# A change to a kernel

A Trainium2 kernel in raw Bass. Each change is traced through the code before it is run; then its result is given, and at the end why.

## The inputs

The reference program's inputs, by name, type and shape:

~~~text
x: float32 [6250, 256]
src: int32 [100000]
dst: int32 [100000]
L0_gnn_W_self: float32 [256, 256]
L0_gnn_W_neigh: float32 [256, 256]
L0_gnn_b: float32 [256]
L0_ffn_gamma: float32 [256]
L0_ffn_beta: float32 [256]
L0_ffn_Wr: float32 [256, 8]
L0_ffn_br: float32 [8]
L0_ffn_W1: float32 [8, 256, 512]
L0_ffn_b1: float32 [8, 512]
L0_ffn_W2: float32 [8, 512, 256]
L0_ffn_b2: float32 [8, 256]
~~~

## The kernel

This version passes the check below. Parts that the changes do not touch are left out, as marked.

~~~python
import math
from contextlib import ExitStack
import concourse.bass as bass
from concourse import mybir
P = 128
F32 = mybir.dt.float32
I32 = mybir.dt.int32
U32 = mybir.dt.uint32
ALU = mybir.AluOpType
ACT = mybir.ActivationFunctionType
AX = mybir.AxisListType
# ... lines 12 to 17 stand in the diff
AHEAD = 5
XF = 3
XP = 6
XR = 9
XW = 3
XY = 6
CONSTS = 16
EMPTY = 18
# ... lines 26 to 34 stand in the diff
MERGE_SEMS = 4
STAGE_BUFFERS = 3
FIRST_LIST = 8
LIST_STEP = 4
FINISH_GAP = (3.45, 3.18)
TILE_GAP = 1.75
BLOCK_STEPS = {"turn": (0, 0), "copy": (1, 0), "product": (2, 1), "x1": (3, 1), "root": (3, 1), "normal": (4, 2),
               "store": (4, 2), "second": (5, 2), "turn_normal": (5, 3), "copy_normal": (6, 3), "router": (7, 4),
               "choose": (8, 4), "shares": (8, 4), "place": (9, 5), "slots": (10, 5), "count": (11, 6), "list": (12, 6),
               "scatter": (13, 7)}
TILE_STEPS = {"turn": (0, 0), "copy": (1, 0), "hidden": (2, 1), "bias": (3, 1), "gelu": (3, 1), "result": (4, 2),
              "weigh": (5, 2), "store": (7, 4), "add": (9, 5)}
DENSE_STEPS = {"hidden": (0, 0), "bias": (1, 0), "gelu": (1, 0), "result": (2, 1), "sum": (3, 1)}
def plan(NB, NG, NE):
    done_at = []
    for n in range(NB - 1):
        g = int((NG * GT * P * math.sqrt((NB - 1 - n) / NB) - 1024) // (GT * P))
        done_at.append(NG - 1 - max(g, 0))
    done_at.append(NG - 1)
    late = NB - 5
    block_at = {step: [] for step in BLOCK_STEPS}
    for n in range(NB):
# ... lines 57 to 63 stand in the diff
                first = max(first, block_at["choose"][-1] + 1 - BLOCK_STEPS["product"][1])
        for step, at in BLOCK_STEPS.items():
            block_at[step].append(first + at[n >= late])
    placed = [n + 1 - sum(d <= n for d in DENSE_BLOCKS) for n in range(NB)]
    lists = []
    for n in [*range(FIRST_LIST, NB - 8, LIST_STEP), NB - 7, NB - 5]:
        lists.append((n, 2 * placed[n] - (NE - 1)))
    lists.append((NB - 3, 2 * placed[NB - 3] + NE * (P - 1) // P))
    runs, tight, list_of = [], [], []
    at = 0.0
    for d, n in enumerate(DENSE_BLOCKS):
        for e in range(NE):
            at = max(at + DENSE_GAP[FIRST_LIST + LIST_STEP <= n < late], block_at["copy_normal"][n] + 1)
            runs.append((at, False, NE * d + e))
    at = 0.0
    for c, (n, upto) in enumerate(lists):
        ready = max(block_at["scatter"][n], block_at["list"][n]) + 2
        for j in range(len(tight), upto):
# ... lines 82 to 84 left out
            at = max(at + (gap if tight[-1] else TILE_GAP), ready)
            list_of.append(c)
            runs.append((at + TILE_STEPS["hidden"][tight[-1]], True, j))
    for i in range(TILES_BEHIND):
        runs[i - TILES_BEHIND] = (NG + i, True, len(tight) - TILES_BEHIND + i)
    order = []
    dense_at = {step: [] for step in DENSE_STEPS}
    tile_at = {step: [] for step in TILE_STEPS}
    slot = 0
    for at, is_tile, i in sorted(runs):
        slot = max(slot + 1, math.ceil(at))
        order.append((is_tile, i))
        if is_tile:
            for step, off in TILE_STEPS.items():
                tile_at[step].append(slot - TILE_STEPS["hidden"][tight[i]] + off[tight[i]])
        else:
            for step, off in DENSE_STEPS.items():
                dense_at[step].append(slot + off[DENSE_BLOCKS[i // NE] >= late])
    tile_at["add"] = [max(tile_at["add"][:j + 1]) for j in range(len(tight))]
# ... lines 104 to 114 stand in the diff
    NP, D = x.shape
    NB = NP // P
    NT = src.shape[1]
    NG = NT // GT
    DK = D // P
    NE, _, H = w1.shape
    HK = H // P
    R = D + 1
    NJ_ALL = (2 * NP + NE * (P - 1)) // P
    CAP = 3 * SHARE
    FILLS = NE * SHARE // (2 * P)
    first_of = [sum(CHUNKS[:c]) for c in range(len(CHUNKS) + 1)]
    LC_N = len(CHUNKS)
    assert CAP >= NP + P and NE * SHARE % (2 * P) == 0
    assert first_of[-1] == NB and NG % GS == 0 and NJ_ALL <= P and DK == 2 and NE == 8
    done_at, block_at, dense_at, lists, tile_at, list_of, order, merges = plan(NB, NG, NE)
    NJ = len(list_of)
    EARLY = NE * len(DENSE_BLOCKS)
# ... lines 133 to 142 left out
    for step, of_tile in (("hidden", "hidden"), ("bias", "bias"), ("gelu", "gelu"), ("result", "result"), ("sum", "weigh")):
        slots_of = [tile_at[of_tile][i] if is_tile else dense_at[step][i] for is_tile, i in order]
        assert all(slots_of[i] < slots_of[i + 1] or order[i][0] and order[i + 1][0] and slots_of[i] == slots_of[i + 1]
                   for i in range(UNITS - 1))
    DENSE = max(block_at["router"][NB - 1], tile_at["hidden"][-1] + 1)
    END = max(tile_at["add"][-1] + 1, DENSE + NE + 1)
    table = nc.dram_tensor("feature_table", [NP, D], F32, kind="Internal").ap()
    expert_out = nc.dram_tensor("expert_out", [NE * CAP + EMPTY * P, D], F32, kind="Internal").ap()
    rows_tab = nc.dram_tensor("expert_rows", [NE * CAP + EMPTY * P, R], F32, kind="Internal").ap()
    def load_values(engine, row, most, **check):
        return nc.values_load_multi_w_load_instructions(row, engines=[engine], min_val=0, max_val=most, **check)[1]
    unchecked = {"skip_runtime_bounds_check_because": "worked out on the chip from node numbers, within these bounds"}
    with ExitStack() as ctx:
        def sb(name, shape, dt=F32):
            return ctx.enter_context(nc.sbuf_tensor(name, shape, dt))
        def sem(name):
# ... lines 159 to 164 stand in the diff
        behind = HK * NE * D
        w1_of = [heap[:, behind + s * DK * H:behind + (s + 1) * DK * H].rearrange("p (k h) -> p k h", k=DK) for s in range(XW)]
        behind += XW * DK * H
        hid = [heap[:, behind + s * H:behind + (s + 1) * H].rearrange("p (k t) -> p k t", k=HK) for s in range(2)]
        assert behind + 2 * H <= NB * D
        agg = sb("agg", [P, NB + 1, D + 1])
        ring = sb("ring", [P, GS * GT, D + 1])
# ... lines 172 to 179 stand in the diff
        bg_sb = sb("bg_sb", [P, D])
        wr_sb = sb("wr_sb", [P, DK, NE])
        br_sb = sb("br_sb", [P, NE])
# ... lines 183 to 187 left out
        ones = sb("ones", [P, P])
        iota = sb("iota", [P, P])
# ... lines 190 to 204 left out
        idx = sb("idx", [P, 1], I32)
        base_i = sb("base_i", [P, NG], I32)
        block_i = sb("block_i", [1, NG], I32)
# ... lines 208 to 214 stand in the diff
        n_missed = sb("n_missed", [P, 2])
        missed_i = sb("missed_i", [1, 1], I32)
        fine = sb("fine", [1, 2])
# ... lines 218 to 244 left out
        full_i = sb("full_i", [1, NE], I32)
        fresh = sb("fresh", [1, NE])
        upto = sb("upto", [1, NE + 1])
        given = sb("given", [1, NE])
        rest_upto = sb("rest_upto", [1, NE + 1])
        handed = sb("handed", [1, NE])
# ... lines 251 to 259 left out
        assert 2 * D + DK * P <= NT
        pair = [sb(f"pair{k}", [P, 2 * D]) for k in range(STAGE_BUFFERS - 1)]
        ring_flat = ring[:, :, :].rearrange("p a b -> p (a b)")
        merge_b = [dst_i[:, DK * P:DK * P + 2 * D].bitcast(F32), *(m[:, :] for m in pair)]
        merge_b += [ring_flat[:, k * 2 * D:(k + 1) * 2 * D] for k in range(GS * GT * (D + 1) // (2 * D))]
# ... lines 265 to 271 stand in the diff
        in_scratch = NT // D
        y_out = [inside[:, s * D:(s + 1) * D] for s in range(in_scratch)] + [sb(f"y_out{s}", [P, D]) for s in range(in_scratch, XY)]
        small_in, dst_in, src_in, w2_in = (sem(n) for n in ("small_in", "dst_in", "src_in", "w2_in"))
# ... lines 275 to 279 left out
        base_ready, ramp_products, miss_sum, miss_ready = (
            sem(n) for n in ("base_ready", "ramp_products", "miss_sum", "miss_ready"))
        chain = sem("chain")
        gathered = [sem(f"gathered{q}") for q in range(GS)]
        hot_ready, summed, copied, moved, added = (sem(n) for n in ("hot_ready", "summed", "copied", "moved", "added"))
# ... lines 285 to 287 left out
        class Pass:
            def __init__(self, name, planned):
# ... lines 290 to 292 left out
                def ring_of(n, depth):
                    return [sem(f"{name}_{n}{s}") for s in range(depth if planned else 1)]
# ... lines 295 to 350 left out
        LAST = NB - 1
        block = ctx.enter_context(nc.Block())
        def group_row(t, i):
            if GS <= t < RAW:
                return rows[2 * (t - GS) + i // 2][:, i % 2, :]
            return ring[:, (t if t < GS else t - RAW + GS) % GS * GT + i, :]
# ... lines 357 to 360 left out
        def routed_in(t, step):
            return [n for n in blocks_in(t, step) if n < LAST and n not in DENSE_BLOCKS]
        def tiles_in(t, step, ahead=0):
            return [j for j in range(NJ) if tile_at[step][j] - ahead == t]
        def early_in(t, step, ahead=0):
            return [u for u in range(EARLY) if dense_at[step][u] - ahead == t]
        def merges_in(t, ahead=0):
            return [i for i in range(STAGE_MERGES) if merges[i][2] - ahead == t]
        def merges_beside(e):
            return range(STAGE_MERGES + sum(MERGES_BESIDE[:e]), min(STAGE_MERGES + sum(MERGES_BESIDE[:e + 1]), len(merges)))
        def tiles_put(hold, S, count):
            if S.planned:
# ... lines 373 to 375 left out
                hold(S.y_put[0], 16 * count)
        def x1_of(S, n):
# ... lines 378 to 383 stand in the diff
        @block.sync
        def _(sp):
# ... lines 386 to 416 left out
            def store_merged(i):
                k = merge_buffer[i]
                sp.wait_ge(merged, i + 1)
                sp.dma_start(nodes(out, NB - 1 - merges[i][0]), merge_b[k][:, 0:D]).then_inc(x_in[k] if k < STAGE_BUFFERS else d_out, 16)
# ... lines 421 to 437 left out
            def store_dense(d):
                sp.wait_ge(d_sum, 2 * NE * (d + 1))
                sp.dma_start(nodes(out, NB - 1 - DENSE_BLOCKS[d]), x1_of(main, DENSE_BLOCKS[d])).then_inc(d_out, 16)
            def load_rows(S, j):
                s = S.slot(j, XR)
                hold(S.y_set, S.freed(j, XR))
                at, = load_values(mybir.EngineType.SP, list_i[0:1, bass.ds(j, 1), 1], NE * CAP + (EMPTY - 1) * P, **unchecked)
                sp.dma_start(row[s][:, :], rows_tab[bass.ds(at, P), :]).then_inc(S.row_in[s], 16)
# ... lines 446 to 450 left out
            def store_rows(S, j):
# ... lines 452 to 458 left out
                at, = load_values(mybir.EngineType.SP, list_i[0:1, bass.ds(j, 1), 1], NE * CAP + (EMPTY - 1) * P, **unchecked)
                sp.dma_start(expert_out[bass.ds(at, P), :], y_out[S.slot(j, XY)][:, :]).then_inc(S.y_put[S.slot(j, 2)], 16)
            load_nodes(main, 0, NB - 1)
            seen = -1
            for t in range(END):
                if t in range(1, 2 * HK, 2):
                    k = t // 2
                    sp.wait_ge(summed, t)
                    sp.dma_start(w2_sb[:, k, :, :], w2[:, k * P:(k + 1) * P, :].rearrange("e p d -> p e d")).then_inc(w2_in, 16)
                if t == 2 * HK + 1:
                    sp.wait_ge(summed, t)
# ... lines 470 to 492 left out
                for j in tiles_in(t, "turn", 2):
# ... lines 494 to 503 left out
            if DENSE_BLOCKS[-1] == LAST - 1:
                sp.wait_ge(added, NG)
# ... lines 506 to 508 left out
            sp.wait_ge(d_sum, 2 * (EARLY + NE))
# ... lines 510 to 512 left out
            sp.wait_ge(d_out, 16 * (len(DENSE_BLOCKS) + 1 + len([k for k in merge_buffer if k >= STAGE_BUFFERS])))
            sp.wait_ge(miss_ready, 1)
# ... lines 515 to 541 left out
        def _(pool):
# ... lines 543 to 549 left out
            pool.memset(ones[:, :], 1.0).then_inc(consts, 1)
            pool.iota(iota[:, :], [[1, P]], base=0, channel_multiplier=0, **precise).then_inc(consts, 1)
            pool.iota(iota_p[:, :], [[0, 1]], base=0, channel_multiplier=1, **precise).then_inc(consts, 1)
            pool.iota(caps[:, :], [[SHARE, NE + 1]], base=0, channel_multiplier=0, **precise).then_inc(consts, 1)
            pool.iota(rows_128[:, :], [[P, P]], base=0, channel_multiplier=0, **precise).then_inc(consts, 1)
# ... lines 555 to 561 left out
            pool.memset(handed[:, :], 0.0).then_inc(consts, 1)
            pool.memset(upto[:, :], 0.0).then_inc(consts, 1)
            pool.wait_ge(consts, 1)
            pool.affine_select(out=ident[:, :], in_=ones[:, :], compare_op=ALU.is_equal, fill=0.0,
                               base=0, pattern=[[-1, P]], channel_multiplier=1).then_inc(consts, 1)
            pool.affine_select(out=upper[:, :], in_=ones[:, :], compare_op=ALU.is_gt, fill=0.0,
                               base=0, pattern=[[1, P]], channel_multiplier=-1).then_inc(consts, 1)
            pool.memset(ring[:, :, D:D + 1], 1.0).then_inc(ring_ones, 1)
            for s in range(2 * (RAW - GS)):
                pool.memset(rows[s][:, :, D:D + 1], 1.0).then_inc(ring_ones, 1)
            def clear(lo, hi):
                for b in range(lo, hi):
                    pool.memset(agg[:, b, :], 0.0).then_inc(agg_zero, 1)
# ... lines 575 to 581 stand in the diff
                    k = g * GT + i
                    pool.indirect_dma_start(group_row(t, i)[:, 0:D], None, x if t < RAW else table,
                                            bass.IndirectOffsetOnAxis(src_sb[:, k:k + 1], 0)).then_inc(gathered[q], 16)
# ... lines 585 to 591 left out
            def take_rows(i):
                n, tiles, at = merges[i]
                k = merge_buffer[i]
                if k >= STAGE_BUFFERS:
                    pool.wait_ge(moved, NG)
# ... lines 597 to 606 left out
            pool.wait_ge(ring_ones, 1 + 2 * (RAW - GS))
# ... lines 608 to 622 left out
            pool.wait_ge(miss_ready, 1)
# ... lines 624 to 649 left out
        def _(act):
# ... lines 651 to 669 left out
            def raw_normal(t):
                act.wait_ge(stats_ready, LC_N + t + 1)
                for i in range(t * GT, (t + 1) * GT):
                    r = group_row(t, i - t * GT)[:, 0:D]
                    last = act.activation(r, r, ACT.Identity, bias=nmr[:, i:i + 1], scale=rstd[:, i:i + 1])
                last.then_inc(feat_ready, 1)
# ... lines 676 to 685 left out
                    raw_root_of(0)
                    raw_root_of(1)
            def copy_partial(t):
# ... lines 689 to 702 stand in the diff
                hold(S.produced, S.freed(n, 2))
                hold(S.sums_turned, n + 1)
                act.copy(sums_t[S.slot(n, 2)][:, :, :], sums_b[:, :].rearrange("p (k t) -> p k t", k=2 * DK)).then_inc(S.sums_copied, 1)
# ... lines 706 to 709 left out
            def second_row(S, n):
                s = S.slot(S.nth(n), XP)
                hold(S.normal, n + 1)
                act.copy(rows[s][:, 1, 0:D], rows[s][:, 0, 0:D]).then_inc(S.second, 1)
            def copy_normal(S, n):
                hold(S.routed, S.freed(n, 2))
                hold(S.normal_turned, n + 1)
                if S.planned and n == 0:
# ... lines 718 to 751 left out
            def dense_gelu(e):
                act.wait_ge(d_biased, e + 1)
                act.activation(hid[e % 2], hid[e % 2], ACT.Gelu).then_inc(d_gelu, 1)
                if e + XW < NE:
# ... lines 756 to 763 stand in the diff
                    if n < NB - 5:
                        copy_normal(main, n)
                for j in tiles_in(t, "copy"):
# ... lines 767 to 784 left out
            act.wait_ge(miss_ready, 1)
# ... lines 786 to 804 left out
        def _(pe):
# ... lines 806 to 817 left out
            for i in range(GT):
                last = pe.matmul(hidden_b[i * SPAN:(i + 1) * SPAN, 0:NG], ones[0:1, 0:SPAN], of_group[:, :, i], start=True, stop=True)
            last.then_inc(ramp_products, 1)
            pe.wait_ge(ring_ones, 1 + 2 * (RAW - GS))
            def turn(to, rows_of):
# ... lines 823 to 825 left out
            def group(t):
                q = t % GS
                pe.wait_ge(hot_ready, t + 1)
                if t < RAW:
                    pe.wait_ge(feat_ready, NB + t + 1)
                pe.wait_ge(gathered[q], 16 * GT * (t // GS + 1))
# ... lines 832 to 845 stand in the diff
                hold(S.normal_copied, issued["normal"] if S.planned else n)
                issued["sums"] += 1
# ... lines 848 to 854 stand in the diff
                    turn(sums_b[:, 0:D], sums_again)
                turn(sums_b[:, D:2 * D], ff[s]).then_inc(S.sums_turned, 1)
            def product(S, n):
# ... lines 858 to 860 left out
                hold(S.c_choose, max(5 * issued["router"] - 4, 0) if S.planned else 5 * n)
                issued["product"] += 1
                if S.planned and n == 0:
# ... lines 864 to 869 left out
            def turn_normal(S, n):
# ... lines 871 to 873 left out
                turn(sums_b, rows[S.slot(S.nth(n), XP)][:, 0, :]).then_inc(S.normal_turned, 1)
# ... lines 875 to 883 left out
            def place(S, n):
# ... lines 885 to 889 left out
                pe.matmul(small_b[:, D + 16:D + 16 + NE], ones[:, :], placed_so_far[:, :], start=False, stop=True).then_inc(S.placed, 1)
            def count(S, c, n):
# ... lines 892 to 895 left out
                pe.matmul(small_b[0:1, D + 32:D + 32 + NE], ones[:, 0:1], placed_so_far[:, :], start=True, stop=True).then_inc(S.counted, 1)
            def turn_row(S, j):
                hold(S.row_in[S.slot(j, XR)], 16 * S.use(j, XR))
                hold(S.row_copied, S.freed(j, 1))
                turn(turned_b, row[S.slot(j, XR)]).then_inc(S.row_turned, 1)
# ... lines 901 to 939 left out
            def dense_hidden(e):
# ... lines 941 to 947 left out
                for c in range(HK):
                    for k in range(DK):
                        last = pe.matmul(dense_hidden_b[e % 2][:, c * P:(c + 1) * P], w1_of[w][:, k, c * P:(c + 1) * P],
                                         normal_t[LAST % 2][:, k, :], start=(k == 0), stop=(k == DK - 1))
                last.then_inc(d_hidden, 1)
            def dense_result(e):
# ... lines 954 to 956 left out
                if e >= 2:
                    pe.wait_ge(d_sum, 2 * (EARLY + e - 1))
                for k in range(HK):
                    last = pe.matmul(dense_result_b[e % 2][:, 0:D], hid[e % 2][:, k, :], w2_sb[:, k, e, :],
# ... lines 961 to 968 stand in the diff
                    turn_row(main, j)
                for u in early_in(t, "hidden"):
                    if u % NE == 0:
                        pe.wait_ge(main.normal_copied, DENSE_BLOCKS[u // NE] + 1)
# ... lines 973 to 978 left out
                for n in routed_in(t, "place"):
                    place(main, n)
# ... lines 981 to 993 left out
                    early_result(u)
                for j in tiles_in(t, "result"):
# ... lines 996 to 1006 stand in the diff
                pe.wait_ge(ring_ones, 2 + 2 * (RAW - GS))
                with pe.Fori(0, NT) as t:
                    pe.wait_ge(m_gathered, 16 * (t + 1))
                    pe.sem_inc(gate_pe, 1)
                    with pe.Fori(0, NB) as w:
                        pe.wait_ge(m_hot, NB * t + w + 1)
                        pe.wait_ge(m_add, NB * t + w + 2)
                        pe.matmul(bank[0][:, 0:D + 1], onehot[:, 0, 0, :], ring[:, 0, :],
# ... lines 1015 to 1035 left out
        def _(dve):
# ... lines 1037 to 1043 left out
            def link(ins):
                links[0] += 1
                ins.then_inc(chain, 1)
                dve.wait_ge(chain, links[0])
# ... lines 1048 to 1067 left out
            def raw_moments(t):
                lo, hi = t * GT, (t + 1) * GT
                dve.wait_ge(feat_ready, hi)
                dve.wait_ge(gathered[t % GS], 16 * GT * (t // GS + 1))
# ... lines 1072 to 1078 left out
            for c in range(LC_N):
# ... lines 1080 to 1086 left out
                link(dve.reciprocal(rstd[:, lo:hi], rstd[:, lo:hi]))
                dve.scalar_tensor_tensor(out=nmr[:, lo:hi], in0=mv[:, lo:hi, 0], scalar=-1.0, in1=rstd[:, lo:hi],
                                         op0=ALU.mult, op1=ALU.mult).then_inc(stats_ready, 1)
            def raw_scales(t):
                lo, hi = t * GT, (t + 1) * GT
                dve.wait_ge(root_ready, LC_N + t + 1)
                link(dve.reciprocal(rstd[:, lo:hi], rstd[:, lo:hi]))
                dve.scalar_tensor_tensor(out=nmr[:, lo:hi], in0=mv[:, lo:hi, 0], scalar=-1.0, in1=rstd[:, lo:hi],
                                         op0=ALU.mult, op1=ALU.mult).then_inc(stats_ready, 1)
# ... lines 1096 to 1105 stand in the diff
            link(dve.tensor_scalar(idx[:, :], idx[:, :], SPAN - 1, None, ALU.bitwise_and))
            link(dve.tensor_copy(in_span[:, :], idx[:, :]))
            link(dve.tensor_scalar(place_i, hidden_b[:, 0:NG], in_span[:, 0:1], None, ALU.add))
            link(dve.tensor_scalar(place_i, place_i, P - 1, None, ALU.bitwise_and))
            dve.tensor_copy(place[:, :], place_i)
            raw_scales(0)
            raw_scales(1)
            for h, of_half in ((0, product_b), (1, sums_b)):
                lo, hi = h * (NT // 2), (h + 1) * (NT // 2)
                dve.tensor_copy(base_i[:, h * (NG // 2):(h + 1) * (NG // 2)],
                                of_half[:, 0:NT // 2].rearrange("p (g i) -> p g i", i=GT)[:, :, 0])
                last = dve.tensor_tensor(target[:, lo:hi], dst_i[:, lo:hi], of_half[:, 0:NT // 2], ALU.subtract)
            link(last)
# ... lines 1119 to 1128 left out
            def claims():
# ... lines 1130 to 1140 left out
                link(dve.scalar_tensor_tensor(out=n_missed[:, 0:1], in0=reached[:, 3:4], scalar=0.0, in1=n_missed[:, 0:1],
                                              op0=ALU.is_lt, op1=ALU.add))
                link(dve.tensor_reduce(fine[:, 0:1], down, AX.X, ALU.add))
                link(dve.tensor_tensor(n_missed[0:1, 0:1], n_missed[0:1, 0:1], fine[:, 0:1], ALU.add))
                for n in range(NB - 1):
                    f, g = NB - 1 - n, NG - 1 - done_at[n]
                    last = dve.tensor_copy(claim[:, f - 1:f], block_i[:, g:g + 1])
                link(last)
                link(dve.tensor_tensor(claim[:, :], claim[:, :], iota[0:1, 1:NB], ALU.is_ge))
                link(dve.tensor_reduce(fine[:, 1:2], claim[:, :], AX.X, ALU.add))
                dve.tensor_tensor(n_missed[0:1, 0:1], n_missed[0:1, 0:1], fine[:, 1:2], ALU.add).then_inc(miss_sum, 1)
            def add_sums(t, blk):
                g = NG - 1 - t
                dve.wait_ge(moved, t + 1)
                if t:
# ... lines 1156 to 1169 stand in the diff
                after(dve.reciprocal(ninv[s][:, :], ninv[s][:, :]))
                x0 = xf[S.slot(n, XF)][:, :]
                hold(S.node_in[S.slot(n, XF)], 32 * S.use(n, XF))
                if S.planned and n == 0:
                    dve.wait_ge(small_in, 16 * 7)
                after(dve.tensor_tensor(x0, x0, bg_sb[:, :], ALU.add))
            def x1_sums(S, n):
# ... lines 1177 to 1179 left out
                after(dve.scalar_tensor_tensor(out=xf[s][:, :], in0=product_b[:, D:2 * D], scalar=ninv[s2][:, 0:1], in1=xf[s][:, :],
                                               op0=ALU.mult, op1=ALU.add))
# ... lines 1182 to 1186 left out
            def normal(S, n):
# ... lines 1188 to 1193 left out
                if S.planned and n == 0:
                    dve.wait_ge(summed, RAW)
                if S.planned and n - 1 in DENSE_BLOCKS:
                    hold(S.normal_turned, n)
                dve.tensor_scalar(rows[p][:, 0, 0:D], x1, nmv[s2][:, 0:1], nscale[s2][:, 0:1],
                                  ALU.subtract, ALU.mult).then_inc(S.normal, 1)
            def choose(S, n):
# ... lines 1201 to 1207 left out
                dve.tensor_tensor(lead[s][:, :], top[s][:, 0:1], top[s][:, 1:2], ALU.subtract).then_inc(S.lead_set, 1)
# ... lines 1209 to 1213 left out
            def slots(S, n, b):
# ... lines 1215 to 1226 left out
                dve.scalar_tensor_tensor(out=rows[s][:, :, D], in0=signs[:, :], scalar=share[s2][:, 0:1], in1=half[:, :],
                                         op0=ALU.mult, op1=ALU.add).then_inc(S.rows_set, 1)
            def hand_out(S, c, first, upto_n, whole):
# ... lines 1230 to 1232 left out
                counts = small_b[0:1, D + 32:D + 32 + NE]
                if S.planned:
                    for i, m in enumerate((*(m for n, m in MERGE_CLAIMS), LAST_CLAIM)):
                        if m == lists[c][0]:
                            dve.tensor_copy(snap[:, i, :], counts)
                if whole:
                    dve.tensor_tensor(end_i[:, :], counts, caps[0:1, 0:NE], ALU.add)
                    after(dve.tensor_scalar(full_i[:, :], counts, float(P - 1), None, ALU.add))
                else:
                    after(dve.tensor_copy(full_i[:, :], counts))
                after(dve.tensor_scalar(full_i[:, :], full_i[:, :], 7, None, ALU.arith_shift_right))
                after(dve.tensor_tensor(fresh[:, :], full_i[:, :], handed[:, :], ALU.subtract))
                after(dve.tensor_scalar(given[:, :], fresh[:, :], -1.0, 0.0, ALU.add, ALU.max))
                after(dve.tensor_tensor_scan(upto[:, 1:], ones[0:1, 0:NE], given[:, :], 0.0, ALU.mult, ALU.add))
# ... lines 1247 to 1254 stand in the diff
                after(dve.tensor_tensor(fresh[:, :], rest_upto[:, 1:], rest_upto[:, 0:NE], ALU.subtract))
# ... lines 1256 to 1261 stand in the diff
                                               op0=ALU.mult, op1=ALU.add))
                dve.tensor_tensor(tile_d[:, :], tile_0[:, 1:], tile_0[:, 0:NE], ALU.subtract)
                after(dve.tensor_tensor(reach[:, 0:k, :], iota[0:1, 0:k].unsqueeze(2).broadcast_to([1, k, NE]),
                                        upto[:, 1:].unsqueeze(1).broadcast_to([1, k, NE]), ALU.is_ge))
                after(dve.tensor_reduce(list_f[:, 0, 0:k], reach[:, 0:k, :], AX.X, ALU.add))
                dve.tensor_scalar(list_i[:, first:upto_n, 0], list_f[:, 0, 0:k], float(NE - 1), None, ALU.min)
                after(dve.tensor_tensor(reach[:, 0:k, :], reach[:, 0:k, :], tile_d[:, :].unsqueeze(1).broadcast_to([1, k, NE]), ALU.mult))
                after(dve.tensor_reduce(list_f[:, 1, 0:k], reach[:, 0:k, :], AX.X, ALU.add))
                after(dve.scalar_tensor_tensor(out=list_f[:, 1, 0:k], in0=rows_128[:, 0:k], scalar=tile_0[:, 0:1], in1=list_f[:, 1, 0:k],
                                               op0=ALU.add, op1=ALU.add))
                dve.tensor_scalar(list_i[:, first:upto_n, 1], list_f[:, 1, 0:k], float(NE * CAP + (EMPTY - 1) * P), None, ALU.min).then_inc(S.listed, 1)
            def merge_claim(k):
                link(dve.scalar_tensor_tensor(out=fresh[:, :], in0=handed[:, :], scalar=float(P), in1=snap[:, k, :],
                                              op0=ALU.mult, op1=ALU.is_lt))
                link(dve.tensor_reduce(late[:, k:k + 1], fresh[:, :], AX.X, ALU.add))
            def share_claim():
# ... lines 1278 to 1289 stand in the diff
                after = linker(halved, i, 1)
                dve.wait_ge(taken[i % MERGE_SEMS], 32 * (i // MERGE_SEMS + 1))
                after(dve.tensor_tensor(m[:, 0:D], m[:, 0:D], m[:, D:2 * D], ALU.add))
                dve.tensor_tensor(m[:, 0:D], m[:, 0:D], x1_of(main, merges[i][0]), ALU.add).then_inc(merged, 1)
            def expert(j):
                return load_values(mybir.EngineType.DVE, list_i[0:1, bass.ds(j, 1), 0], NE - 1, **unchecked)[0]
# ... lines 1296 to 1301 left out
            def weighted(S, j, e):
# ... lines 1303 to 1308 left out
                dve.tensor_scalar(y[:, :], y[:, :], row[S.slot(j, XR)][:, D:D + 1], None, ALU.mult).then_inc(S.y_set, 1)
# ... lines 1310 to 1320 left out
            def early_sum(u):
# ... lines 1322 to 1324 left out
                dve.scalar_tensor_tensor(out=y, in0=b2_sb[:, e, :], scalar=spread[1][:, e:e + 1], in1=y,
                                         op0=ALU.mult, op1=ALU.add).then_inc(d_sum, 1)
                dve.wait_ge(d_sum, 2 * u + 1)
                dve.wait_ge(main.result, unit_of_dense[u] + 1)
                dve.scalar_tensor_tensor(out=y, in0=result_b[:, 0:D], scalar=spread[1][:, e:e + 1], in1=y,
                                         op0=ALU.mult, op1=ALU.add).then_inc(d_sum, 1)
# ... lines 1331 to 1338 left out
            def dense_sum(e):
                y = x1_of(main, LAST)
                dve.wait_ge(d_sum, 2 * (EARLY + e))
                dve.scalar_tensor_tensor(out=y, in0=b2_sb[:, e, :], scalar=spread[1][:, e:e + 1], in1=y,
                                         op0=ALU.mult, op1=ALU.add).then_inc(d_sum, 1)
                dve.wait_ge(d_sum, 2 * (EARLY + e) + 1)
                dve.wait_ge(d_result, e + 1)
                dve.scalar_tensor_tensor(out=y, in0=dense_result_b[e % 2][:, 0:D], scalar=spread[1][:, e:e + 1], in1=y,
# ... lines 1347 to 1366 stand in the diff
                        one_hots(t + 2)
                    if t + 2 < RAW:
                        raw_scales(t + 2)
                if t == 3:
# ... lines 1371 to 1377 stand in the diff
                    if u == 0:
                        dve.wait_ge(w2_in, 16 * (HK + 2))
# ... lines 1380 to 1386 left out
                for n in blocks_in(t, "list"):
                    if n in list_at:
                        c = list_at[n]
                        hand_out(main, c, lists[c - 1][1] if c else 0, lists[c][1], c == len(lists) - 1)
# ... lines 1391 to 1398 left out
                for e in dense_in(t):
                    dense_bias(e)
                    if e == 0:
                        dense_shares(LAST, 3 * len(DENSE_BLOCKS))
# ... lines 1403 to 1407 left out
                    x1_sums(main, n)
                for u in early_in(t, "sum"):
# ... lines 1410 to 1421 stand in the diff
                    add_rows(i)
            for i in range(STAGE_MERGES + sum(MERGES_BESIDE), len(merges)):
                add_rows(i)
            n_miss = dve.value_load(missed_i[0:1, 0:1], min_val=0, max_val=2 * NT * P)
            with dve.If(n_miss > 0):
# ... lines 1427 to 1432 left out
                with dve.Fori(0, NT) as t:
                    with dve.Fori(0, NB) as w:
                        dve.wait_ge(m_sum, NB * t + w + 1)
                        dve.tensor_scalar(onehot[:, 0, 0, :], iota[:, :], target[:, bass.ds(t, 1)], None,
                                          ALU.is_equal).then_inc(m_hot, 1)
# ... lines 1438 to 1442 left out
                        dve.tensor_tensor(a, a, bank[0][:, 0:D + 1], ALU.add).then_inc(m_add, 1)
# ... lines 1444 to 1446 left out
                dve.memset(handed[:, :], 0.0).then_inc(edges_done, 1)
# ... lines 1448 to 1474 left out
def kernel(x, src, dst, L0_gnn_W_self, L0_gnn_W_neigh, L0_gnn_b, L0_ffn_gamma, L0_ffn_beta, L0_ffn_Wr, L0_ffn_br,
# ... lines 1476 to 1483 left out
    def columns(a, fill):
        whole = np.full(e_pad, fill, a.dtype)
# ... lines 1486 to 1506 left out
~~~

## The check

Each version is built for the chip and then run in the instruction-level simulator with its race detector on. The run must end, and the outputs must be finite and agree with the reference within bounds. A version can fail by a data race, a semaphore race, a deadlock, NaN or inf, wrong values, a read of memory that it has not written, or a refusal by the build. The simulator fills memory that was never written with NaN and refuses most reads of bytes that still belong to an earlier tile.

## Change 1, to the kernel above

~~~diff
--- before.py
+++ after.py
@@ -12,6 +12,8 @@
 EPS = 1e-5
 GT = 4
 GS = 4
+ROWS_AHEAD = 2
+NODE_HOTS = 6
 SPAN = P // GT
 LC = 7
 CHUNKS = (3, *[LC] * 6, 4)
@@ -26,9 +28,10 @@
 SHARE = 17 * P
 RAW = 6
 DENSE_BLOCKS = (0, 3, 6, 9, 18, 27, 47)
-DENSE_GAP = (1.25, 2.3)
+DENSE_GAP = (1.1, 2.3)
 MERGE_CLAIMS = ((28, 12), (32, 16), (36, 20), (40, 24), (44, 28))
 LAST_CLAIM = 40
+UNCLAIMED = 4
 MERGES_BESIDE = (3, 3, 3, 2, 2, 2, 2, 2)
 TILES_BEHIND = 2
 MERGE_BUFFERS = 15
@@ -57,7 +60,7 @@
         if n == NB - 1:
             first = NG + 1
         else:
-            first = max(done_at[n] + 2, AHEAD + math.ceil(FINISH_GAP[0] * min(n, FIRST_LIST + LIST_STEP) + FINISH_GAP[1] * max(n - FIRST_LIST - LIST_STEP, 0)), block_at["turn"][-1] + 3 if n else 0)
+            first = max(done_at[n] + 3, AHEAD + math.ceil(FINISH_GAP[0] * min(n, FIRST_LIST + LIST_STEP) + FINISH_GAP[1] * max(n - FIRST_LIST - LIST_STEP, 0)), block_at["turn"][-1] + 3 if n else 0)
         if n >= late:
             first = max(first, *(block_at[step][-1] - at[1] for step, at in BLOCK_STEPS.items()))
             if n == late:
@@ -104,11 +107,11 @@
     merges = []
     at = 0
     claimed = [(lists[[n for n, _ in lists].index(n)][1], upto) for n, upto in MERGE_CLAIMS]
-    for tiles, upto in (*claimed, (lists[-1][1] - NE, LAST_CLAIM), (lists[-1][1], NB - 3)):
+    for tiles, upto in (*claimed, (lists[-1][1] - UNCLAIMED, LAST_CLAIM), (lists[-1][1], NB - 3)):
         at = max(at, tile_at["add"][tiles - 1] + 4)
         for m in range(len(merges) and merges[-1][0] + 1, upto + 1):
             if m not in DENSE_BLOCKS:
-                merges.append((m, tiles, at if tiles < lists[-1][1] - NE and at < NG else None))
+                merges.append((m, tiles, at if tiles <= lists[-2][1] and at < NG else None))
                 at += 2
     return done_at, block_at, dense_at, lists, tile_at, list_of, order, merges
 def build(nc, x, src, dst, w_self, w_neigh, b_gnn, gamma, beta, w_r, b_r, w1, b1, w2, b2, out):
@@ -159,6 +162,7 @@
             return ctx.enter_context(nc.semaphore(name))
         bank = [ctx.enter_context(nc.psum_tensor(f"bank{i}", [P, 512], F32)) for i in range(8)]
         turned_b, hidden_b, result_b, sums_b, product_b, small_b = bank[2:8]
+        partial_b, moved_b = bank[0], bank[1]
         heap = sb("heap", [P, NB * D])
         xs = heap[:, :].rearrange("p (b d) -> p b d", b=NB)
         w2_sb = heap[:, 0:HK * NE * D].rearrange("p (k e d) -> p k e d", k=HK, e=NE)
@@ -172,8 +176,9 @@
         onehot = sb("onehot", [P, GS, GT, P])
         onehot_flat = onehot[:, :, :, :].rearrange("p a b c -> p (a b c)")
         tile_hot = [onehot_flat[:, q * P:(q + 1) * P].rearrange("p (i m) -> p i m", i=GT) for q in range(GS)]
-        node_hot = [onehot_flat[:, (GS + q) * P:(GS + q + 1) * P] for q in range(GS)]
-        partial = [onehot_flat[:, 2 * GS * P + s * (D + 1):2 * GS * P + (s + 1) * (D + 1)] for s in range(2)]
+        node_hot = [onehot_flat[:, (GS + q) * P:(GS + q + 1) * P] for q in range(NODE_HOTS)]
+        moving = (GS + NODE_HOTS) * P
+        partial = [onehot_flat[:, moving + s * (D + 1):moving + (s + 1) * (D + 1)] for s in range(2)]
         sums_again = onehot_flat[:, GT * P:GT * P + D]
         ws_sb = sb("ws_sb", [P, DK, D])
         wn_sb = sb("wn_sb", [P, DK, D])
@@ -208,7 +213,7 @@
         in_first = sb("in_first", [P, NG])
         in_second = sb("in_second", [P, NG])
         place_i = in_second[:, :].bitcast(I32)
-        place = onehot_flat[:, 2 * GS * P + 2 * (D + 1):2 * GS * P + 2 * (D + 1) + NG]
+        place = onehot_flat[:, moving + 2 * (D + 1):moving + 2 * (D + 1) + NG]
         in_span = sb("in_span", [P, 1])
         reached = sb("reached", [P, 4])
         tile_base = target[0:1, :]
@@ -265,7 +270,7 @@
         merge_b += [onehot_flat[:, k * 2 * D:(k + 1) * 2 * D] for k in range(MERGE_BUFFERS - len(merge_b))]
         again_b = merge_b[0]
         snap = sb("snap", [1, len(MERGE_CLAIMS) + 1, NE])
-        first_pass = sb("first_pass", [1, NE])
+        ahead_of_list = sb("ahead_of_list", [1, NE])
         late = sb("late", [1, len(MERGE_CLAIMS) + 4])
         row = [sb(f"row{s}", [P, R]) for s in range(XR)]
         row_t = [sb(f"row_t{s}", [P, DK, P]) for s in range(2)]
@@ -378,6 +383,10 @@
             return agg[:, NB - 1 - n, 0:D] if S.planned else agg[:, bass.ds(n, 1), 0:D].rearrange("p o d -> p (o d)")
         def slots_at(S, n):
             return slots_of[:, NB - 1 - n, :] if S.planned else slot_1[:, :]
+        def added_in(t):
+            return min(t + 2, NG)
+        def sums_by(t):
+            return sum(added_in(u) <= t for u in range(NG))
         def dense_in(t):
             return [e for e in range(NE) if DENSE + e == t]
         list_at = {n: c for c, (n, upto_n) in enumerate(lists)}
@@ -575,7 +584,7 @@
             def gather(t):
                 g, q = NG - 1 - t, t % GS
                 if t >= RAW:
-                    pool.wait_ge(summed, (t - GS if t - GS >= RAW else t - RAW) + 1)
+                    pool.wait_ge(summed, (t - ROWS_AHEAD if t - GS >= RAW else t - RAW) + 1)
                 if t >= GS:
                     pool.wait_ge(gathered[q], 16 * GT * (t // GS))
                 for i in range(GT):
@@ -689,14 +698,14 @@
                 act.wait_ge(summed, t + 1)
                 if t >= 2:
                     act.wait_ge(moved, t - 1)
-                act.copy(partial[t % 2], bank[0][:, 0:D + 1]).then_inc(copied, 1)
+                act.copy(partial[t % 2], partial_b[:, 0:D + 1]).then_inc(copied, 1)
             raw_normal(0)
             raw_normal(1)
             raw_root_of(2)
             raw_root_of(3)
             for t in range(RAW - 2):
+                raw_normal(t + 2)
                 copy_partial(t)
-                raw_normal(t + 2)
                 if t + 4 < RAW:
                     raw_root_of(t + 4)
             def copy_sums(S, n):
@@ -756,8 +765,8 @@
                     act.wait_ge(d_hidden, e + 1)
                     load_w1(e + XW)
             for t in range(END):
-                if RAW - 2 <= t < NG:
-                    copy_partial(t)
+                if RAW - 1 <= t <= NG:
+                    copy_partial(t - 1)
                 for n in blocks_in(t, "copy"):
                     copy_sums(main, n)
                 for n in blocks_in(t, "copy_normal"):
@@ -832,14 +841,14 @@
                 if t >= 1:
                     pe.wait_ge(copied, t)
                 for i in range(GT):
-                    last = pe.matmul(bank[0][i * SPAN:(i + 1) * SPAN, 0:D + 1], tile_hot[q][:, i, :], group_row(t, i),
+                    last = pe.matmul(partial_b[i * SPAN:(i + 1) * SPAN, 0:D + 1], tile_hot[q][:, i, :], group_row(t, i),
                                      start=True, stop=True)
                 last.then_inc(summed, 1)
             def move(t):
                 pe.wait_ge(copied, t + 1)
                 if t >= 1:
                     pe.wait_ge(added, t)
-                pe.matmul(bank[1][:, 0:D + 1], node_hot[t % GS], partial[t % 2], start=True, stop=True).then_inc(moved, 1)
+                pe.matmul(moved_b[:, 0:D + 1], node_hot[t % NODE_HOTS], partial[t % 2], start=True, stop=True).then_inc(moved, 1)
             issued = {"sums": 0, "normal": 0, "product": 0, "router": 0, "count": 0}
             def turn_sums(S, n, b):
                 s = S.slot(n, XF)
@@ -848,7 +857,8 @@
                 hold(S.node_in[s], 32 * S.use(n, XF))
                 hold(S.sums_copied, S.freed(n, 1))
                 if S.planned:
-                    pe.wait_ge(added, max(done_at[n] + 1, block_at["turn"][n] - 1))
+                    assert sums_by(block_at["turn"][n] - 1) > done_at[n]
+                    pe.wait_ge(added, sums_by(block_at["turn"][n] - 1))
                     turn(sums_b[:, 0:D], agg[:, b, 0:D])
                 else:
                     hold(S.sums_set, n + 1)
@@ -961,8 +971,8 @@
                                      start=(k == 0), stop=(k == HK - 1))
                 last.then_inc(d_result, 1)
             for t in range(END):
-                if t < NG:
-                    group(t)
+                if t == NG:
+                    move(NG - 1)
                 for n in blocks_in(t, "turn"):
                     turn_sums(main, n, NB - 1 - n)
                 for j in tiles_in(t, "turn"):
@@ -996,11 +1006,13 @@
                     if j == 0:
                         pe.wait_ge(w2_in, 16 * (HK + 2))
                     results(main, j)
+                if 1 <= t < NG:
+                    move(t - 1)
                 if t < NG:
-                    move(t)
+                    group(t)
                 if t == 3:
                     pe.wait_ge(miss_sum, 1)
-                    pe.matmul(small_b[0:1, 0:1], n_missed[:, 0:1], ones[:, 0:1], start=True, stop=True).then_inc(ramp_products, 1)
+                    pe.matmul(small_b[0:1, 2 * D - 1:2 * D], n_missed[:, 0:1], ones[:, 0:1], start=True, stop=True).then_inc(ramp_products, 1)
             pe.wait_ge(miss_ready, 1)
             n_miss = pe.value_load(missed_i[0:1, 0:1], min_val=0, max_val=2 * NT * P)
             with pe.If(n_miss > 0):
@@ -1096,10 +1108,12 @@
             def one_hots(t):
                 g, q = NG - 1 - t, t % GS
                 if t >= GS:
-                    dve.wait_ge(moved, t - GS + 1)
+                    dve.wait_ge(summed, t - GS + 1)
                 dve.tensor_tensor(tile_hot[q], iota[:, 0:SPAN].unsqueeze(1).broadcast_to([P, GT, SPAN]),
                                   target[:, g * GT:(g + 1) * GT].unsqueeze(2).broadcast_to([P, GT, SPAN]), ALU.is_equal)
-                dve.tensor_scalar(node_hot[q], iota[:, :], place[:, g:g + 1], None, ALU.is_equal).then_inc(hot_ready, 1)
+                if t >= NODE_HOTS:
+                    dve.wait_ge(moved, t - NODE_HOTS + 1)
+                dve.tensor_scalar(node_hot[t % NODE_HOTS], iota[:, :], place[:, g:g + 1], None, ALU.is_equal).then_inc(hot_ready, 1)
             dve.wait_ge(ramp_products, 1)
             dve.wait_ge(consts, CONSTS)
             link(dve.tensor_copy(idx[:, :], iota_p[:, :]))
@@ -1156,14 +1170,14 @@
                     dve.wait_ge(added, t)
                 for n, mask in ((0, in_first), (1, in_second)):
                     a = agg[:, bass.ds(blk + n, 1), :].rearrange("p o d -> p (o d)")
-                    last = dve.scalar_tensor_tensor(out=a, in0=bank[1][:, 0:D + 1], scalar=mask[:, g:g + 1],
+                    last = dve.scalar_tensor_tensor(out=a, in0=moved_b[:, 0:D + 1], scalar=mask[:, g:g + 1],
                                                     in1=a, op0=ALU.mult, op1=ALU.add)
                 last.then_inc(added, 1)
             def degrees(S, n, b):
                 s = S.slot(n, 2)
                 after = linker(S.c_degree, 3 * n, 3)
                 if S.planned:
-                    dve.wait_ge(added, min(block_at["turn"][n], NG))
+                    dve.wait_ge(added, sums_by(block_at["turn"][n]))
                 else:
                     dve.tensor_copy(sums_again, agg[:, bass.ds(b, 1), 0:D].rearrange("p o d -> p (o d)")).then_inc(S.sums_set, 1)
                 after(dve.tensor_scalar(ninv[s][:, :], agg[:, bass.ds(b, 1), D], 1.0, None, ALU.max))
@@ -1247,8 +1261,6 @@
                 after(dve.tensor_scalar(upto[:, 1:], upto[:, 1:], float(k), None, ALU.min))
                 dve.tensor_copy(rest_upto[:, 0:1], upto[:, NE:])
                 after(dve.tensor_tensor(given[:, :], upto[:, 1:], upto[:, 0:NE], ALU.subtract))
-                if S.planned and whole:
-                    dve.tensor_tensor(first_pass[:, :], handed[:, :], given[:, :], ALU.add)
                 after(dve.tensor_tensor(fresh[:, :], fresh[:, :], given[:, :], ALU.subtract))
                 after(dve.tensor_tensor_scan(rest_upto[:, 1:], ones[0:1, 0:NE], fresh[:, :], 0.0, ALU.mult, ALU.add))
                 after(dve.tensor_scalar(rest_upto[:, 1:], rest_upto[:, 1:], rest_upto[:, 0:1], float(k), ALU.add, ALU.min))
@@ -1256,6 +1268,8 @@
                 after(dve.tensor_tensor(given[:, :], given[:, :], fresh[:, :], ALU.add))
                 after(dve.tensor_tensor_scan(upto[:, 1:], ones[0:1, 0:NE], given[:, :], 0.0, ALU.mult, ALU.add))
                 after(dve.tensor_tensor(fresh[:, :], handed[:, :], upto[:, 0:NE], ALU.subtract))
+                if S.planned and whole:
+                    dve.tensor_copy(ahead_of_list[:, :], fresh[:, :])
                 dve.tensor_tensor(handed[:, :], fresh[:, :], upto[:, 1:], ALU.add)
                 dve.tensor_copy(tile_0[:, NE:], caps[0:1, NE:])
                 after(dve.scalar_tensor_tensor(out=tile_0[:, 0:NE], in0=fresh[:, :], scalar=float(P), in1=caps[0:1, 0:NE],
@@ -1278,12 +1292,13 @@
                 k = len(MERGE_CLAIMS)
                 link(dve.tensor_scalar(fresh[:, :], small_b[0:1, D + 32:D + 32 + NE], float(SHARE - P), None, ALU.is_gt))
                 link(dve.tensor_reduce(late[:, k:k + 1], fresh[:, :], AX.X, ALU.add))
-                link(dve.scalar_tensor_tensor(out=fresh[:, :], in0=first_pass[:, :], scalar=float(P), in1=snap[:, k, :],
-                                              op0=ALU.mult, op1=ALU.is_lt))
-                dve.tensor_scalar(late[:, k + 2:k + 3], rest_upto[:, 0:1], float(lists[-1][1] - lists[-2][1] - NE), None, ALU.is_gt)
+                link(dve.tensor_scalar(full_i[:, :], snap[:, k, :], float(P - 1), None, ALU.add))
+                link(dve.tensor_scalar(full_i[:, :], full_i[:, :], 7, None, ALU.arith_shift_right))
+                link(dve.tensor_tensor(fresh[:, :], full_i[:, :], ahead_of_list[:, :], ALU.subtract))
+                link(dve.tensor_scalar(fresh[:, :], fresh[:, :], float(lists[-1][1] - UNCLAIMED - lists[-2][1]), None, ALU.is_gt))
                 link(dve.tensor_reduce(late[:, k + 1:k + 2], fresh[:, :], AX.X, ALU.add))
-                link(dve.tensor_reduce(late[:, k + 3:k + 4], late[:, 0:k + 3], AX.X, ALU.add))
-                dve.tensor_tensor(missed_i[:, :], late[:, k + 3:k + 4], n_missed[0:1, 1:2], ALU.add).then_inc(miss_ready, 1)
+                link(dve.tensor_reduce(late[:, k + 2:k + 3], late[:, 0:k + 2], AX.X, ALU.add))
+                dve.tensor_tensor(missed_i[:, :], late[:, k + 2:k + 3], n_missed[0:1, 1:2], ALU.add).then_inc(miss_ready, 1)
             def add_rows(i):
                 k = merge_buffer[i]
                 m = merge_b[k]
@@ -1347,20 +1362,20 @@
                                          op0=ALU.mult, op1=ALU.add).then_inc(d_sum, 1)
             def group_sums(t):
                 hold(main.sums_turned, len([n for n in range(LAST) if block_at["turn"][n] <= t]))
-                beside = [u for u in range(EARLY) if DENSE_BLOCKS[u // NE] == LAST - 1 and dense_at["sum"][u] < t]
+                beside = [u for u in range(EARLY) if DENSE_BLOCKS[u // NE] == LAST - 1 and dense_at["sum"][u] <= t]
                 if beside:
                     dve.wait_ge(d_sum, 2 * (beside[-1] + 1))
-                add_sums(t - 1, window_of.pop(t - 1))
+                add_sums(t - 2, window_of.pop(t - 2))
             of_tile, window_of = {}, {}
             for t in range(END):
-                if t == NG or RAW <= t < NG:
-                    group_sums(t)
+                if t == NG:
+                    group_sums(NG)
+                if t >= 2 and (t - 2) % GS == 0 and t - 2 < NG:
+                    g = NG - 1 - (t - 2)
+                    windows = load_values(mybir.EngineType.DVE, block_i[0:1, g - GS + 1:g + 1], NB - 1, **unchecked)
+                    for i in range(GS):
+                        window_of[t - 2 + i] = windows[GS - 1 - i]
                 if t < NG:
-                    if t % GS == 0:
-                        g = NG - 1 - t
-                        windows = load_values(mybir.EngineType.DVE, block_i[0:1, g - GS + 1:g + 1], NB - 1, **unchecked)
-                        for i in range(GS):
-                            window_of[t + i] = windows[GS - 1 - i]
                     if t + 2 < RAW:
                         raw_moments(t + 2)
                     if t + 2 < NG:
@@ -1371,7 +1386,7 @@
                     claims()
                 if t == 5:
                     dve.wait_ge(ramp_products, 2)
-                    link(dve.tensor_copy(n_missed[0:1, 1:2], small_b[0:1, 0:1]))
+                    link(dve.tensor_copy(n_missed[0:1, 1:2], small_b[0:1, 2 * D - 1:2 * D]))
                 for n in blocks_in(t, "normal"):
                     normal(main, n)
                 for u in early_in(t, "bias"):
@@ -1410,12 +1425,14 @@
                     if u % NE == 0:
                         dense_shares(DENSE_BLOCKS[u // NE], 3 * (u // NE))
                     if DENSE_BLOCKS[u // NE] == LAST - 1:
-                        dve.wait_ge(added, min(t, NG))
+                        dve.wait_ge(added, sums_by(t - 1))
                     early_sum(u)
                 for j in tiles_in(t, "weigh"):
                     weighted(main, j, of_tile.pop(j))
-                if 1 <= t < RAW:
+                if 2 <= t < NG:
                     group_sums(t)
+                if t == NG:
+                    group_sums(NG + 1)
                 for n in blocks_in(t, "turn"):
                     degrees(main, n, NB - 1 - n)
                 for i in merges_in(t):
~~~

### Trace

1. Hunks in order.
 - Constants: `ROWS_AHEAD = 2`, `NODE_HOTS = 6`, `UNCLAIMED = 4`; first `DENSE_GAP` 1.25 to 1.1.
 - `plan`: a block's `first` is `done_at[n] + 3`; merge thresholds use `UNCLAIMED`, staging uses `lists[-2][1]`.
 - `partial_b, moved_b` name banks 0 and 1.
 - `onehot_flat` is re-cut: six `node_hot`, `moving`, `partial`, `place`.
 - `first_pass` becomes `ahead_of_list` [1, NE].
 - `added_in`, `sums_by` are new.
 - Pool `gather` waits on `summed` for `t - ROWS_AHEAD`.
 - ACT: `raw_normal` before `copy_partial`; in the loop `copy_partial(t - 1)`.
 - PE: `move(t - 1)` then `group(t)` at the end of slot t, `move(NG-1)` at the top of slot NG; miss product goes to `small_b` column 2D-1.
 - DVE: `one_hots` waits split; `add_sums(t - 2)`; windows load two slots later; `degrees` and early sums wait on `sums_by`; hand-out and share claim rewritten.

2. Sizes. `sum(CHUNKS)` is 3+42+4 = 49, so NB = 49 and LAST = 48. `2 * D + DK * P <= NT` with DK = 2, D = 256 gives NT >= 768, so NG >= 192; NT is at most 1024 from the `of_half[:, 0:NT // 2]` read of one bank, so NG <= 256. `onehot_flat` has 4*4*128 = 2048 columns. `tile_hot` is 0..511, `node_hot` 512..1279, `moving` = 1280, two partials end at 1794, `place` ends at 1794+NG. NG <= 254 fits. NG itself is not printed; about 196 agrees with the schedule's constants.

3. Can a re-cut region be overwritten while in use? `tile_hot[t%4]` is rewritten after `summed >= t-3`, which is group t-4 complete, its last reader. `node_hot[t%6]` is rewritten after `moved >= t-5`, which is move t-6. `partial[t%2]` is rewritten after `moved >= t-1`, which is move t-2. The merge buffers that lie over ring and onehot wait `pool.wait_ge(moved, NG)`, which follows every group and move. `sums_again` overlaps `node_hot` only in the unplanned pass. All are closed by these waits.

4. Ring slots. For t >= 10 the slot `(t - RAW + GS) % GS` was last read by group t-4; `summed >= t-1` is stricter. For t = 6..9 the last reader is t-6 and the wait is `t - RAW + 1`. Memory is safe. A stricter wait could stall Pool, but gather(t) waits only on group t-2, which needs gather t-2, issued earlier on Pool. Pool's own slot order is left out.

5. PSUM handover. Group t waits `copied >= t`, so ACT has finished with `partial_b`. Move t waits `copied >= t+1` and `added >= t`, so DVE has finished with `moved_b`. Writer and reader never share a bank in time, which the Trainium skill's PSUM page on bank collisions requires.

6. First trips, for a deadlock. DVE slot 0: moments(2), one_hots(2), scales(2), which needs root(2), issued by ACT before its loop. ACT then runs raw_normal(2), copy_partial(0), root(4). PE slot 0 runs group(0), slot 1 move(0) and group(1). DVE slot 2 runs moments(4), one_hots(4) (summed 1), scales(4) (root 4), then add 0 (moved 1). DVE slot 3 needs root(5), which ACT issues after copy_partial(1), itself needing summed 2 only. PE move(1) needs added 1, from DVE slot 2. raw_normal(5) needs scales(5) in DVE slot 3. No cycle appears. ACT's prelude copies 0..3, and its loop copies 4 at t = 5 through NG-1 at t = NG: every index once.

7. Middle trip t = 50. ACT copies 49 after group 49 in PE slot 49. DVE adds 48 late in its slot, needing move 48 from PE slot 49. PE move 49 needs copied 50 and added 49, the latter being that same add 48. DVE's work before the add needs PE products printed before the move in the slot, not group 50. `one_hots(52)` needs summed 49 and moved 47. It proceeds.

8. Tail. At t = NG PE starts with move(NG-1), which needs added NG-1; DVE starts with `group_sums(NG)`, adding NG-2, whose move was in PE slot NG-1. Then `group_sums(NG + 1)` adds NG-1. Windows load at t = 2, 6, ..., NG-2, giving keys 0..NG-1, each popped once. Would `hold(main.sums_turned, ...)` at slot NG wait for a turn PE issues after move(NG-1)? That needs a block below LAST turning at NG or, for the second call, at NG + 1. For NG = 196, `done_at[47]` is 169 and it turns at 172. It does not happen.

9. `sums_by(t)` is t-1 below NG and NG from NG on. Turn at t waits t-2 adds, all from DVE slots before t; block 0: `done_at` 4, first 7, 5 > 4. `first >= done + 3` makes the assert hold; block 48 turns at NG+1 and sees NG. DVE's add in slot t waits for turns at or before t, so PE's read of `agg` is ordered against it. `degrees` waits t-1, and the add t-2 is issued earlier in the same slot.

10. `beside` now uses `<= t`. For 2 <= t < NG `group_sums(t)` stands after `early_sum`, so the waited count is already issued, and the early sum waits `sums_by(t-1)` = t-2 adds, all earlier. At slot NG the call stands first: would a block-47 sum at slot NG or NG+1 be waited for before its issue? Block 47's `copy_normal` is 172+3, so units start at 176, spaced 1.1, the eighth at 183.7. Even with a tile between every two, the last slot is about 192 and its sum 193. That is below 196, though the margin is narrow and the tile gap lines are left out.

11. Miss product. Column 511 is inside the 512-column bank; the write is at PE slot 3, the DVE read at slot 5 after `ramp_products` 2. `start=True` clears bits of the bank's first quadrant, but the first `place`, block 1's, comes at slot 19, so no open accumulation there is lost. Closed.

12. Hand-out. The removed and added lines are not under `after`, so its counts stay. `ahead_of_list` copies `fresh` after the `after` that wrote it, and later `after` waits on the same queue cover it before `share_claim`. `fresh` is handed minus list prefix, so `full - ahead_of_list` is the list position by which an expert's snapshot rows are complete; comparing with 85-71 = 14 is right. Can it flag too much? Expert 7 gives roughly total minus one or two, near 14, so a false flag is possible; that only leads to the second pass, which recomputes. `late[:, 0:k + 2]` reads columns 0..k-1 from `merge_claim`, k and k+1 from here; column k+2 is only the result. `full_i` is int32 with an arithmetic shift, as in the hand-out.

13. Merges. `claimed` thresholds reach at most tile 71, from block 44's list, so `tiles <= lists[-2][1]` stages the same set as `< 81`; the 85-tile merges get None and are not looked up by slot.

14. Weighing: every changed buffer has its wait, every index runs once, and the loops are acyclic in what is printed. The riskiest access is DVE's `agg` update in slot t against PE's turn, closed by `hold(main.sums_turned, ...)` and `pe.wait_ge(added, sums_by(block_at["turn"][n] - 1))`. The residual risk is the tail's `beside` wait and Pool's hidden order, either of which would be a deadlock. The forecast is a pass.

Verdict before the run: it passes the check (chance of passing: 77 in 100).

### Result

The version passed the check. It also gave the right result on a Trainium2 chip.

## Why change 1 passed

A near version failed with a data race:

~~~text
RaceCondition: Single-core race (core 0)
READ(expert_out) without proper synchronization with prior op WRITE(expert_out) that updates p_y_put0 to 688, but this READ only waited on p_y_put0 >= 672. Both are SDMA packets (numbered per (queue, engine) ring, over the whole run, in the order their producers registered them): prior is packets on HWDGE queue of SP (qSPDynamicHW) engines 0,1,2,3,4,5,6,7,8,9,10,11,12,13,14,15 (#564 on engine 0); current is packet #932 on SWDGE queue 0 (qPoolDynamic) engine 10: different DMA queues, and nothing but a waited semaphore orders packets across queues. Remedy: wait the earlier DMA's semaphore before [cut]
[cut]
~~~

From that version to this one (the hunks that bear on the fault; one other is left out):

~~~diff
--- before.py
+++ after.py
@@ -32,4 +32,5 @@
 MERGE_CLAIMS = ((28, 12), (32, 16), (36, 20), (40, 24), (44, 28))
 LAST_CLAIM = 40
+UNCLAIMED = 4
 MERGES_BESIDE = (3, 3, 3, 2, 2, 2, 2, 2)
 TILES_BEHIND = 2
@@ -107,9 +108,9 @@
     at = 0
     claimed = [(lists[[n for n, _ in lists].index(n)][1], upto) for n, upto in MERGE_CLAIMS]
-    for tiles, upto in (*claimed, (lists[-1][1] - NE, LAST_CLAIM), (lists[-1][1], NB - 3)):
+    for tiles, upto in (*claimed, (lists[-1][1] - UNCLAIMED, LAST_CLAIM), (lists[-1][1], NB - 3)):
         at = max(at, tile_at["add"][tiles - 1] + 4)
         for m in range(len(merges) and merges[-1][0] + 1, upto + 1):
             if m not in DENSE_BLOCKS:
-                merges.append((m, tiles, at if tiles < lists[-1][1] - NE and at < NG else None))
+                merges.append((m, tiles, at if tiles <= lists[-2][1] and at < NG else None))
                 at += 2
     return done_at, block_at, dense_at, lists, tile_at, list_of, order, merges
@@ -1261,6 +1262,4 @@
                 dve.tensor_copy(rest_upto[:, 0:1], upto[:, NE:])
                 after(dve.tensor_tensor(given[:, :], upto[:, 1:], upto[:, 0:NE], ALU.subtract))
-                if S.planned and whole:
-                    dve.tensor_tensor(first_pass[:, :], handed[:, :], given[:, :], ALU.add)
                 after(dve.tensor_tensor(fresh[:, :], fresh[:, :], given[:, :], ALU.subtract))
                 after(dve.tensor_tensor_scan(rest_upto[:, 1:], ones[0:1, 0:NE], fresh[:, :], 0.0, ALU.mult, ALU.add))
@@ -1270,4 +1269,6 @@
                 after(dve.tensor_tensor_scan(upto[:, 1:], ones[0:1, 0:NE], given[:, :], 0.0, ALU.mult, ALU.add))
                 after(dve.tensor_tensor(fresh[:, :], handed[:, :], upto[:, 0:NE], ALU.subtract))
+                if S.planned and whole:
+                    dve.tensor_copy(ahead_of_list[:, :], fresh[:, :])
                 dve.tensor_tensor(handed[:, :], fresh[:, :], upto[:, 1:], ALU.add)
                 dve.tensor_copy(tile_0[:, NE:], caps[0:1, NE:])
@@ -1292,10 +1293,11 @@
                 link(dve.tensor_scalar(fresh[:, :], small_b[0:1, D + 32:D + 32 + NE], float(SHARE - P), None, ALU.is_gt))
                 link(dve.tensor_reduce(late[:, k:k + 1], fresh[:, :], AX.X, ALU.add))
-                link(dve.scalar_tensor_tensor(out=fresh[:, :], in0=first_pass[:, :], scalar=float(P), in1=snap[:, k, :],
-                                              op0=ALU.mult, op1=ALU.is_lt))
-                dve.tensor_scalar(late[:, k + 2:k + 3], rest_upto[:, 0:1], float(lists[-1][1] - lists[-2][1] - NE), None, ALU.is_gt)
+                link(dve.tensor_scalar(full_i[:, :], snap[:, k, :], float(P - 1), None, ALU.add))
+                link(dve.tensor_scalar(full_i[:, :], full_i[:, :], 7, None, ALU.arith_shift_right))
+                link(dve.tensor_tensor(fresh[:, :], full_i[:, :], ahead_of_list[:, :], ALU.subtract))
+                link(dve.tensor_scalar(fresh[:, :], fresh[:, :], float(lists[-1][1] - UNCLAIMED - lists[-2][1]), None, ALU.is_gt))
                 link(dve.tensor_reduce(late[:, k + 1:k + 2], fresh[:, :], AX.X, ALU.add))
-                link(dve.tensor_reduce(late[:, k + 3:k + 4], late[:, 0:k + 3], AX.X, ALU.add))
-                dve.tensor_tensor(missed_i[:, :], late[:, k + 3:k + 4], n_missed[0:1, 1:2], ALU.add).then_inc(miss_ready, 1)
+                link(dve.tensor_reduce(late[:, k + 2:k + 3], late[:, 0:k + 2], AX.X, ALU.add))
+                dve.tensor_tensor(missed_i[:, :], late[:, k + 2:k + 3], n_missed[0:1, 1:2], ALU.add).then_inc(miss_ready, 1)
             def add_rows(i):
                 k = merge_buffer[i]
~~~

The tightest place is Pool's read of `expert_out` for merges up to `LAST_CLAIM`. The rule, from code and message: the read must wait for the stores of every tile holding those rows.

Recounted: `lists[-1][1]` is 89, `lists[-2][1]` is 71, so the near version's threshold was 81 tiles and this one's is 85. Stores alternate over two `y_put` semaphores. 688 is 43 stores on one of them, so the prior write is tile index 84, the 85th. Its read waited only for 672. Why 672 and not the 656 that 81 tiles would give is not derivable: `take_rows` and most of `tiles_put` are left out.

The near claim assumed that first-pass tiles fill the first ten places of the last list. The code then adds `fresh` into `given` and scans `upto` again, so the list runs expert by expert and a first-pass tile can stand near its end. From `ahead_of_list` the claim now works out the true list position and checks it against 85 - 71 = 14, and waiting for 85 tiles needs 43 stores on that semaphore, 688.

The first kernel has the same `first_pass` lines and threshold; the printed lines do not show what protected it, likely its different schedule. The chip run gave the right result; no chip run of the near version is shown.

The trace in hindsight. Steps 12 and 13 came nearest: the true list position, 14, and 85 tiles. Step 14 named `agg` against the turn as riskiest; the near run points to `expert_out`.

Step 4, "waits only on group t-2": `gather` also has `pool.wait_ge(gathered[q], 16 * GT * (t // GS))`, and for t = 6 to 9 it waits for group t-6.

Step 12, "that only leads to the second pass", holds for a false flag, where the expert's snapshot rows lie in earlier lists. Where they do reach past place 14 of the last list, a merge reads a tile whose store its wait did not count, which is the near version's race.

Steps 4, 10 and 14 rested on left-out lines (Pool's order, the tile gap), step 8 on a guessed NG of 196. The pass settles the tail's `beside` wait and Pool's order in the simulator.

To carry over. When a merge waits for a count of finished tiles instead of all of them, work out the last list position that its rows can occupy in the final order of the list, and compare it with the stores counted by the wait.
